# A change to a kernel

A Trainium2 kernel in Tile for eight cores. Each change is traced through the code before it is run; then its result is given, and at the end why.

## The inputs

From the reference program:

~~~python
kernel_name = 'mk_prb_d1_jaxref_r4_67fb46'
~~~

The reference program's inputs, by name, type and shape, before any split over the cores:

~~~text
L0_attn_x: bfloat16 [16, 512, 256]
L0_attn_Wq: bfloat16 [256, 256]
L0_attn_bq: bfloat16 [256]
L0_attn_Wk: bfloat16 [256, 256]
L0_attn_bk: bfloat16 [256]
L0_attn_Wv: bfloat16 [256, 256]
L0_attn_bv: bfloat16 [256]
L0_attn_Wo: bfloat16 [256, 256]
L0_attn_bo: bfloat16 [256]
L0_ffn_gate_weight: bfloat16 [16, 256]
L0_ffn_expert_up: bfloat16 [16, 256, 128]
L0_ffn_expert_down: bfloat16 [16, 128, 256]
L0_ffn_shared_up: bfloat16 [256, 512]
L0_ffn_shared_down: bfloat16 [512, 256]
~~~

## The kernel

This version passes the check below.

~~~python
import contextlib
import numpy as np
import concourse.bass as bass
from concourse import mybir
from concourse.libnrt import (
    PhysicalAddress,
    get_dma_mask_from_physical,
    logical_to_physical_core_id,
)
BF = mybir.dt.bfloat16
F32 = mybir.dt.float32
I32 = mybir.dt.int32
U16 = mybir.dt.uint16
ALU = mybir.AluOpType
ACT = mybir.ActivationFunctionType
AX = mybir.AxisListType
ENG = mybir.EngineType
N_CORES = 8
P = 128
H = 256
NT = 8
NB = 2
TPB = 4
E = 16
I = 128
PIECES = [(t, t + 1) for t in range(NT)]
def input_shard_spec():
    return {"L0_attn_x": (("core_a", "core_b", "hbm"), None, None)}
def _const_bf():
    r = np.zeros((P, 32), dtype=np.float32)
    for c in range(P):
        r[c, (127 - c) // 4] = 16.0 ** ((127 - c) % 4)
    return np.concatenate([np.eye(P, dtype=np.float32), r], axis=1)
def _const_f():
    tagb = (4 * (np.arange(P) // 32) * 0x1111).astype(np.float32)[:, None]
    idx = np.arange(4, dtype=np.float32)
    row = np.concatenate([3.0 - idx, idx]).astype(np.float32)
    bits = np.concatenate([3 - np.arange(4), 7 - np.arange(8)]).astype(np.int32).view(np.float32)
    pos = 1.0 + np.arange(8)[None, :] + 4.0 * np.arange(NT)[:, None]
    row = np.concatenate([row, bits, pos.ravel().astype(np.float32)])
    return np.concatenate([tagb, np.tile(row[None, :], (P, 1))], axis=1).astype(np.float32)
def kernel(tc, ins, outs):
    nc = tc.nc
    out = outs[0]
    x = ins["L0_attn_x"]
    wq, wk, wv, wo = (ins["L0_attn_W" + c] for c in "qkvo")
    bq, bk, bv, bo = (ins["L0_attn_b" + c] for c in "qkvo")
    gate = ins["L0_ffn_gate_weight"]
    eup, edn = ins["L0_ffn_expert_up"], ins["L0_ffn_expert_down"]
    sup, sdn = ins["L0_ffn_shared_up"], ins["L0_ffn_shared_down"]
    cb_arr = _const_bf()
    cf_arr = _const_f()
    cb_d = nc.inline_tensor(cb_arr.astype(mybir.dt.np(BF)))
    cf_d = nc.inline_tensor(cf_arr)
    with contextlib.ExitStack() as es:
        wp = es.enter_context(tc.tile_pool(name="w", bufs=1))
        ap = es.enter_context(tc.tile_pool(name="a", bufs=1))
        rp = es.enter_context(tc.tile_pool(name="r", bufs=2))
        mp = es.enter_context(tc.tile_pool(name="mm", bufs=4, space=bass.MemoryType.PSUM))
        hp = es.enter_context(tc.tile_pool(name="ht", bufs=2, space=bass.MemoryType.PSUM))
        cp = es.enter_context(tc.tile_pool(name="acc", bufs=2, space=bass.MemoryType.PSUM))
        gath = [
            ap.tile([P, N_CORES, t1 - t0, H], BF, name=f"gath{q}") for q, (t0, t1) in enumerate(PIECES)
        ]
        mine = ap.tile([P, NT, H], BF, name="mine")
        cc = es.enter_context(
            tc.collective(
                replica_groups=[list(range(N_CORES))],
                shared_outs=[g[:] for g in gath],
                sems=len(PIECES) + 2,
            )
        )
        es.enter_context(
            tc.manual_schedule(engines={ENG.PE, ENG.Activation, ENG.DVE, ENG.Pool, ENG.SP})
        )
        def mm(shape=(P, 512), dt=F32):
            return mp.tile(list(shape), dt, name="mm", tag="mm")
        def ht(shape=(P, 512), dt=F32):
            return hp.tile(list(shape), dt, name="ht", tag="ht")
        def acc(shape=(P, 512), dt=F32):
            return cp.tile(list(shape), dt, name="acc", tag="acc")
        xin = ap.tile([P, NT, H], BF, name="xin")
        cb = wp.tile([P, P + 32], BF, name="cb")
        cf = wp.tile([P, 21 + 8 * NT], F32, name="cf")
        wqn = wp.tile([P, 2, H], BF, name="wqn")
        wkn = wp.tile([P, 2, H], BF, name="wkn")
        won = wp.tile([P, 2, H], BF, name="won")
        wvn = wp.tile([P, 2, H], BF, name="wvn")
        gn = wp.tile([E, H], BF, name="gn")
        bqv = wp.tile([P, 2, 2], BF, name="bqv")
        brow = wp.tile([P, H], BF, name="brow")
        bob = wp.tile([P, H], BF, name="bob")
        sun = wp.tile([P, 2, 512], BF, name="sun")
        sdw = wp.tile([P, 4, H], BF, name="sdw")
        wu = [wp.tile([P, 4, 512], BF, name=f"wu{k}") for k in range(2)]
        wd = wp.tile([P, 4, 4, H], BF, name="wd")
        def load_x(t0, t1):
            b, n = divmod(t0, TPB)
            nc.sync.dma_start(
                out=xin[:, t0:t1, :],
                in_=x[b].rearrange("(p n) c -> p n c", n=TPB)[:, n : n + t1 - t0, :],
            )
        def load_w(dst, src):
            nc.sync.dma_start(out=dst[:], in_=src.rearrange("(k p) c -> p k c", p=P))
        nc.gpsimd.memset(brow[:], 0.0)
        nc.gpsimd.memset(brow[0:2, :], 1.0)
        nc.gpsimd.dma_start(out=brow[0:1, :], in_=bk[None, :])
        load_x(0, 2)
        nc.sync.dma_start(out=cb[:], in_=cb_d[:, :])
        load_x(2, 4)
        load_w(wkn, wk)
        load_x(4, 8)
        nc.sync.dma_start(out=gn[:], in_=gate[:, :])
        load_w(wqn, wq)
        nc.sync.dma_start(out=bqv[:, 0, :], in_=bq.rearrange("(k p) -> p k", p=P))
        nc.sync.dma_start(out=bqv[:, 1, :], in_=bv.rearrange("(k p) -> p k", p=P))
        nc.sync.dma_start(out=cf[:], in_=cf_d[:, :])
        load_w(won, wo)
        load_w(wvn, wv)
        load_w(sun, sup)
        nc.sync.dma_start(out=bob[:], in_=bo[None, :].to_broadcast([P, H]))
        for k in range(2):
            nc.sync.dma_start(
                out=wu[k][:].rearrange("p b (m i) -> p (b m) i", m=4),
                in_=eup[:, k * P : (k + 1) * P, :].rearrange("e p i -> p e i"),
            )
        load_w(sdw, sdn)
        for g in range(4):
            nc.sync.dma_start(
                out=wd[32 * g : 32 * g + 32].rearrange("r m k c -> r (m k) c"),
                in_=edn[4 * g : 4 * g + 4].rearrange("m (k r) c -> r (m k) c", r=32),
            )
        ident = cb[:, 0:P]
        rmat = cb[:, P : P + 32]
        tagb = cf[:, 0:1]
        lohi = cf[:, 1:9]
        gidx = cf[:, 5:9]
        gbits = cf[:, 9:13].bitcast(I32)
        sbits = cf[:, 13:21].bitcast(I32)
        slotpos = cf[:, 21 : 21 + 8 * NT]
        ones = wp.tile([P, P], BF, name="ones")
        nc.vector.memset(ones[:], 1.0)
        warm = wp.tile([P, 512], BF, name="warm")
        nc.vector.memset(warm[:], 1.0)
        onef = wp.tile([P, 8 * NT], F32, name="onef")
        nc.vector.memset(onef[:], 1.0)
        quad = wp.tile([P, 4, P], BF, name="quad")
        neg1 = wp.tile([P, 1], F32, name="neg1")
        nc.vector.memset(neg1[:], -1.0)
        mhalf = wp.tile([P, 2], F32, name="mhalf")
        nc.gpsimd.memset(mhalf[:], -0.5)
        dmy = wp.tile([P, 1], F32, name="dmy")
        nc.scalar.activation(dmy[:], neg1[:], ACT.Exp)
        wps = acc()
        def fill(n):
            for _ in range(n):
                nc.tensor.matmul(wps[:], ones[:], warm[:], start=True, stop=True)
        fill(7)
        def transpose_w(src, bank):
            ps = bank((P, 2, H), BF)
            for k in range(2):
                for o in range(2):
                    nc.tensor.transpose(
                        ps[:, k, o * P : (o + 1) * P], src[:, o, k * P : (k + 1) * P], ident
                    )
            return ps
        def keep(ps, name, eng, dt=BF):
            dst = wp.tile(list(ps.shape), dt, name=name)
            if eng is nc.vector:
                eng.tensor_copy(dst[:], ps[:])
            else:
                eng.copy(dst[:], ps[:])
            return dst
        st = ap.tile([P, NT, 6], F32, name="st")
        mv = ap.tile([P, NT, 2], F32, name="mv")
        vpe = ap.tile([P, NT], F32, name="vpe")
        rstd = ap.tile([P, NT], F32, name="rstd")
        nmr = ap.tile([P, NT], F32, name="nmr")
        xn = ap.tile([P, NT, H], BF, name="xn")
        xb = ap.tile([P, NT, H], F32, name="xb")
        xT = [ap.tile([P, 2, TPB * P], BF, name=f"xT{b}") for b in range(NB)]
        ke = ap.tile([P, NT, H], BF, name="ke")
        kf = ap.tile([P, NT, H], BF, name="kf")
        kps = {}
        def xTt(t, k):
            b, n = divmod(t, TPB)
            return xT[b][:, k, n * P : (n + 1) * P]
        def stats(p):
            for t in (2 * p, 2 * p + 1):
                nc.vector.bn_stats(st[:, t, :], xin[:, t, :])
            for t in (2 * p, 2 * p + 1):
                nc.vector.bn_aggr(mv[:, t, :], st[:, t, :])
            sl = slice(2 * p, 2 * p + 2)
            nc.gpsimd.tensor_scalar(vpe[:, sl], mv[:, sl, 1], 1e-5, None, ALU.add)
            nc.gpsimd.tensor_tensor(rstd[:, sl], vpe[:, sl], mhalf[:], ALU.pow)
        def shift(p):
            sl = slice(2 * p, 2 * p + 2)
            nc.vector.scalar_tensor_tensor(
                nmr[:, sl], mv[:, sl, 0], -1.0, rstd[:, sl], ALU.mult, ALU.mult
            )
        def apply(t, eng):
            if eng is nc.vector:
                eng.tensor_scalar(
                    xn[:, t, :], xin[:, t, :], mv[:, t, 0:1], rstd[:, t : t + 1],
                    ALU.subtract, ALU.mult,
                )
            else:
                eng.activation(
                    xn[:, t, :], xin[:, t, :], ACT.Identity,
                    bias=nmr[:, t : t + 1], scale=rstd[:, t : t + 1],
                )
        lr = acc((P, NT * E))
        lps = lr[:, 0 : NT * E].rearrange("p (t e) -> p t e", e=E)
        def transpose_x(p):
            tp = ht((P, 2, 2, P), BF)
            b, n0 = divmod(2 * p, TPB)
            for n in range(2):
                for k in range(2):
                    nc.tensor.transpose(
                        tp[:, k, n, :], xn[:, 2 * p + n, k * P : (k + 1) * P], ident
                    )
            xps[p] = tp
        xps = {}
        def copy_xT(p, eng):
            b, n0 = divmod(2 * p, TPB)
            dst = xT[b][:, :, n0 * P : (n0 + 2) * P]
            src = xps[p][:].rearrange("p k n c -> p k (n c)")
            if eng is nc.vector:
                eng.tensor_copy(dst, src)
            else:
                eng.copy(dst, src)
        def logits(p):
            for t in (2 * p, 2 * p + 1):
                for k in range(2):
                    nc.tensor.matmul(
                        lps[:, t, :], xTt(t, k), gT[:, k, 0:E], start=(k == 0), stop=(k == 1)
                    )
        def k_mm(p, n):
            pre = p in kps and p >= 2
            if n == 0 and not pre:
                kps[p] = mm((P, 2, H))
            ps = kps[p]
            for k in range(2):
                nc.tensor.matmul(
                    ps[:, n, :], xTt(2 * p + n, k), wkT[:, k, :],
                    start=(k == 0 and not pre), stop=(k == 1 and pre and n == 1),
                )
            if not pre:
                nc.tensor.matmul(ps[:, n, :], ones[:], brow[:], start=False, stop=True)
        def k_pre(p):
            kps[p] = mm((P, 2, H))
            nc.tensor.matmul(
                kps[p][:].rearrange("p n c -> p (n c)"), ones[:],
                brow[:].unsqueeze(1).to_broadcast([P, 2, H]), start=True, stop=False,
            )
        def k_exp(p):
            nc.scalar.activation(ke[:, 2 * p : 2 * p + 2, :], kps[p][:], ACT.Exp, bias=neg1[:])
        def k_fin(p):
            sl = slice(2 * p, 2 * p + 2)
            nc.vector.scalar_tensor_tensor(
                kf[:, sl, :].rearrange("p n c -> p (n c)"),
                ke[:, sl, :].rearrange("p n c -> p (n c)"), 1.0,
                kps[p][:].rearrange("p n c -> p (n c)"), ALU.min, ALU.max,
            )
        def wvo_mm(hh):
            for k in range(2):
                nc.tensor.matmul(
                    vps[:, hh, :], wvn[:, k, hh * P : (hh + 1) * P], woT[:, k, :],
                    start=(k == 0), stop=(k == 1),
                )
        stats(0)
        stats(1)
        wkp = transpose_w(wkn, mm)
        fill(2)
        gps = ht((P, 2, E), BF)
        for k in range(2):
            nc.tensor.transpose(gps[:, k, :], gn[:, k * P : (k + 1) * P], ident[0:E, 0:E])
        shift(0)
        apply(1, nc.scalar)
        apply(0, nc.vector)
        transpose_x(0)
        wkT = keep(wkp, "wkT", nc.scalar)
        copy_xT(0, nc.scalar)
        gT = keep(gps, "gT", nc.scalar)
        stats(2)
        apply(2, nc.vector)
        stats(3)
        apply(3, nc.vector)
        wqp = transpose_w(wqn, mm)
        k_pre(2)
        k_pre(3)
        k_mm(0, 0)
        transpose_x(1)
        k_mm(0, 1)
        copy_xT(1, nc.scalar)
        logits(0)
        wop = transpose_w(won, acc)
        apply(4, nc.vector)
        apply(5, nc.vector)
        wqT = keep(wqp, "wqT", nc.vector)
        transpose_x(2)
        copy_xT(2, nc.scalar)
        apply(6, nc.vector)
        apply(7, nc.vector)
        woT = keep(wop, "woT", nc.vector)
        k_mm(1, 0)
        k_exp(0)
        transpose_x(3)
        copy_xT(3, nc.vector)
        k_mm(1, 1)
        k_exp(1)
        logits(1)
        logits(2)
        k_mm(2, 0)
        k_mm(2, 1)
        logits(3)
        k_fin(0)
        k_mm(3, 0)
        k_mm(3, 1)
        vps = acc((P, 2, H))
        wvo_mm(0)
        wvo_mm(1)
        T = NT
        ex = ap.tile([P, T * E], F32, name="ex")
        nc.scalar.activation(ex[:], lr[:, 0 : NT * E], ACT.Exp, scale=-1.0)
        e1 = ap.tile([P, T * E], F32, name="e1")
        nc.vector.tensor_scalar(e1[:], ex[:], 1e30, 1.0, ALU.min, ALU.add)
        sc = ap.tile([P, T * E], F32, name="sc")
        nc.vector.reciprocal(sc[:], e1[:])
        bvr = wp.tile([P, 2, P], BF, name="bvr")
        nc.gpsimd.tensor_copy(bvr[:], bqv[:, 1, :].unsqueeze(2).to_broadcast([P, 2, P]))
        bqc = wp.tile([P, 2], F32, name="bqc")
        nc.gpsimd.tensor_copy(bqc[:], bqv[:, 0, :])
        bps = mm((P, H))
        for k in range(2):
            nc.tensor.matmul(bps[:], bvr[:, k, :], woT[:, k, :], start=(k == 0), stop=(k == 1))
        k_exp(2)
        k_exp(3)
        wvo = keep(vps, "wvo", nc.scalar)
        bvo = keep(bps, "bvo", nc.scalar, F32)
        bq1 = wp.tile([P, 2], F32, name="bq1")
        nc.vector.tensor_scalar(bq1[:], bqc[:], 1.0, None, ALU.add)
        k_fin(1)
        s5 = sc[:].rearrange("p (x a b) -> p x a b", a=2, b=2)
        mx = ap.tile([P, T * 4, 2], F32, name="mx")
        u = ap.tile([P, T * 4, 2], F32, name="u")
        nc.vector.tensor_tensor(mx[:], s5[:, :, :, 0], s5[:, :, :, 1], ALU.max)
        nc.vector.tensor_tensor(u[:], s5[:, :, :, 0], s5[:, :, :, 1], ALU.add)
        t1 = ap.tile([P, T * 4], F32, name="t1")
        nc.vector.tensor_tensor(t1[:], mx[:, :, 0], mx[:, :, 1], ALU.add)
        u1 = ap.tile([P, T * 4], F32, name="u1")
        nc.vector.tensor_tensor(u1[:], u[:, :, 0], u[:, :, 1], ALU.max)
        gs = ap.tile([P, T, 4], F32, name="gs")
        nc.vector.tensor_tensor(gs[:].rearrange("p t g -> p (t g)"), t1[:], u1[:], ALU.max)
        k_fin(2)
        gk = ap.tile([P, T, 4], F32, name="gk")
        nc.vector.scalar_tensor_tensor(
            gk[:].bitcast(I32), gs[:].bitcast(I32), -4,
            gbits.unsqueeze(1).to_broadcast([P, T, 4]), ALU.bitwise_and, ALU.bitwise_or,
        )
        gt = ap.tile([P, T, 4, 4], F32, name="gt")
        nc.vector.tensor_tensor(
            gt[:], gk[:].unsqueeze(2).to_broadcast([P, T, 4, 4]),
            gk[:].unsqueeze(3).to_broadcast([P, T, 4, 4]), ALU.is_gt,
        )
        cnt = ap.tile([P, T, 4], F32, name="cnt")
        nc.vector.tensor_reduce(cnt[:], gt[:], AX.X, ALU.add)
        k_fin(3)
        pr = ap.tile([P, T, 2, 4], F32, name="pr")
        for j in range(2):
            nc.vector.scalar_tensor_tensor(
                pr[:, :, j], cnt[:], 1.5,
                lohi[:, 4 * j : 4 * j + 4].unsqueeze(1).to_broadcast([P, T, 4]),
                ALU.is_lt, ALU.mult,
            )
        G = ap.tile([P, T, 2], F32, name="G")
        nc.vector.tensor_reduce(G[:], pr[:], AX.X, ALU.max)
        nc.vector.tensor_scalar(G[:, :, 0], G[:, :, 0], -1.0, 3.0, ALU.mult, ALU.add)
        rr = ap.tile([P, T * 2, 32], BF, name="rr")
        nc.vector.tensor_tensor(
            rr[:],
            rmat.unsqueeze(1).to_broadcast([P, T * 2, 32]),
            G[:].rearrange("p t j -> p (t j)").unsqueeze(2).to_broadcast([P, T * 2, 32]),
            ALU.mult,
        )
        tags = ap.tile([P, T, 2, 32], U16, name="tags")
        def make_tags():
            tps = mm()
            nc.tensor.matmul(
                tps[:], ones[:], rr[:].rearrange("p a q -> p (a q)"), start=True, stop=True
            )
            nc.scalar.activation(
                tags[:].rearrange("p t j q -> p (t j q)"), tps[:], ACT.Identity, bias=tagb
            )
        qT = [ap.tile([P, 2, TPB * P], BF, name=f"qT{b}") for b in range(NB)]
        qps, qes = {}, {}
        def q_mm(i):
            b, o = divmod(i, 2)
            ps = ht() if i < 2 else acc()
            for k in range(2):
                nc.tensor.matmul(
                    ps[:], wqT[:, k, o * P : (o + 1) * P], xT[b][:, k, :], start=(k == 0), stop=(k == 1)
                )
            qps[i] = ps
        def q_exp(i):
            o = i % 2
            qe = rp.tile([P, TPB * P], BF, name="qe", tag="qe", bufs=4)
            nc.scalar.activation(qe[:], qps[i][:], ACT.Exp, bias=bqc[:, o : o + 1])
            qes[i] = ap.tile([P, TPB * P], BF, name=f"qe{i}")
            nc.gpsimd.tensor_scalar(qes[i][:], qe[:], 1.0, None, ALU.min)
        def q_fin(i):
            b, o = divmod(i, 2)
            nc.vector.scalar_tensor_tensor(
                qT[b][:, o, :], qps[i][:], bq1[:, o : o + 1], qes[i][:], ALU.add, ALU.max
            )
        for t in range(T):
            nc.gpsimd.tensor_tensor(xb[:, t, :], xin[:, t, :], bob[:], ALU.add)
        nc.gpsimd.memset(quad[:], 0.0)
        for j in range(4):
            nc.gpsimd.memset(quad[:, j, 32 * j : 32 * j + 32], 1.0)
        for i in range(4):
            q_mm(i)
            q_exp(i)
        hs = [ap.tile([P, 4, TPB * P], BF, name=f"hs{b}") for b in range(NB)]
        def shared_up(b, f):
            ps = mm()
            for k in range(2):
                nc.tensor.matmul(
                    ps[:], sun[:, k, f * P : (f + 1) * P], xT[b][:, k, :],
                    start=(k == 0), stop=(k == 1),
                )
            nc.scalar.activation(hs[b][:, f, :], ps[:], ACT.Silu)
        mt = [ap.tile([P, 2, H + 2], BF, name=f"mt{b}") for b in range(NB)]
        gsbs, kss = {}, {}
        def kv_g(b):
            gp = mm((P, 2, H))
            for hh in range(2):
                for n in range(TPB):
                    t = b * TPB + n
                    nc.tensor.matmul(
                        gp[:, hh, :], xn[:, t, hh * P : (hh + 1) * P], kf[:, t, :],
                        start=(n == 0), stop=(n == TPB - 1),
                    )
            gsb = rp.tile([P, 2, H], BF, name="gsb")
            nc.scalar.copy(gsb[:], gp[:])
            kp = mm((P, 2))
            for dh in range(2):
                for n in range(TPB):
                    t = b * TPB + n
                    nc.tensor.matmul(
                        kp[:, dh : dh + 1], kf[:, t, dh * P : (dh + 1) * P], ones[:, 0:1],
                        start=(n == 0), stop=(n == TPB - 1),
                    )
            ks = rp.tile([P, 2], F32, name="ks")
            nc.scalar.copy(ks[:], kp[:])
            gsbs[b], kss[b] = gsb, ks
        mpss = {}
        def kv_m(b):
            gsb = gsbs[b]
            mps = ht((P, 2, H))
            mpss[b] = mps
            for dh in range(2):
                for k in range(2):
                    nc.tensor.matmul(
                        mps[:, dh, :], gsb[:, k, dh * P : (dh + 1) * P], wvo[:, k, :],
                        start=(k == 0), stop=(k == 1),
                    )
        def kv_fin(b, dh):
            ks, mps = kss[b], mpss[b]
            nc.vector.scalar_tensor_tensor(
                mt[b][:, dh, 0:H], bvo[:], ks[:, dh : dh + 1], mps[:, dh, :], ALU.mult, ALU.add
            )
            if dh == 1:
                nc.vector.tensor_scalar(mt[b][:, :, H], ks[:], 1e-6, None, ALU.add)
        ov = out.rearrange("(r b) (p n) c -> b p r n c", b=NB, n=TPB)
        def own(t):
            b, n = divmod(t, TPB)
            nc.scalar.dma_start(out=ov[b, :, 0, n, :], in_=mine[:, t, :])
        def send(q):
            t0, t1 = PIECES[q]
            b, n0 = divmod(t0, TPB)
            n1 = n0 + t1 - t0
            for arm in tc.SwitchCoreId([ENG.Pool, ENG.SP], n=128):
                lg = arm.logical
                base = lg - lg % N_CORES
                rank = lg % N_CORES
                root = logical_to_physical_core_id(base, 0)
                pa = PhysicalAddress.from_phys(root)
                def mask_of(r):
                    return get_dma_mask_from_physical(logical_to_physical_core_id(base + r, 0), root)
                if rank == 0:
                    if q == 0:
                        cc.wait_entry_barrier(synchronizes=[g[:] for g in gath])
                    incs = sum(bin(mask_of(r)).count("1") for r in range(1, N_CORES))
                    cc.wait_inc(cc.sems[q], incs, acquire=[gath[q][:]])
                    nc.sync.dma_start(
                        out=ov[b, :, 1:N_CORES, n0:n1, :], in_=gath[q][:, 1:N_CORES]
                    )
                else:
                    engines = bin(mask_of(rank)).count("1")
                    done = cc.sems[len(PIECES) + (engines > 8)]
                    cc.remote_dma(
                        gath[q][:, rank], mine[:, t0:t1, :],
                        remote_sem=cc.sems[q], pid=pa.pnc, routing_id=pa.rid,
                        dma_engine_mask=mask_of(rank), local_sem=done,
                    )
                    cc.wait_inc(
                        done, engines, acquire_for_writing=[mine[:, t0:t1, :]],
                        block_collective=(q == len(PIECES) - 1),
                    )
        aps = {}
        def attn(t):
            b, n = divmod(t, TPB)
            ps = mm((P, H + 1))
            for dh in range(2):
                nc.tensor.matmul(
                    ps[:], qT[b][:, dh, n * P : (n + 1) * P], mt[b][:, dh, 0 : H + 1],
                    start=(dh == 0), stop=(dh == 1),
                )
            aps[t] = ps
        def attn_rz(t):
            rz = rp.tile([P, 1], F32, name="rz")
            V.reciprocal(rz[:], aps[t][:, H : H + 1])
            rzs[t] = rz
        rzs = {}
        def turn(t):
            hT = rp.tile([P, 4, P], BF, name="hT", tag="hT", bufs=3)
            ps = ht((P, 4, P), BF)
            for k in range(4):
                nc.tensor.transpose(
                    ps[:, k, :], he[t][:, k, 0:4, :].rearrange("p s r -> p (s r)"), ident
                )
            nc.scalar.copy(hT[:], ps[:])
            hTs[t] = [hT[:, k, :] for k in range(4)]
        def down(t):
            b, n = divmod(t, TPB)
            o = acc((P, H))
            for f in range(4):
                nc.tensor.matmul(
                    o[:], hs[b][:, f, n * P : (n + 1) * P], sdw[:, f, :], start=(f == 0), stop=False
                )
            for k in range(4):
                nc.tensor.matmul_sparse(
                    o[:], hTs[t][k], dtags[:, t, :], wd[:, :, k, :],
                    start=False, stop=(k == 3),
                )
            ops[t] = o
        ops = {}
        def down_last(t):
            b, n = divmod(t, TPB)
            os = [acc((P, P)), mm((P, P))]
            for f in range(4):
                for c in range(2):
                    nc.tensor.matmul(
                        os[c][:], hs[b][:, f, n * P : (n + 1) * P], sdw[:, f, c * P : (c + 1) * P],
                        start=(f == 0), stop=False,
                    )
            for c in range(2):
                for k in range(4):
                    nc.tensor.matmul_sparse(
                        os[c][:], hTs[t][k], dtags[:, t, :], wd[:, :, k, c * P : (c + 1) * P],
                        start=False, stop=(k == 3),
                    )
            for c in range(2):
                sl = slice(c * P, (c + 1) * P)
                V.tensor_tensor(mine[:, t, sl], os[c][:], xb[:, t, sl], ALU.add)
        def final(t):
            V.tensor_tensor(mine[:, t, :], ops[t][:], xb[:, t, :], ALU.add)
        def attn_act(t):
            ctx = rp.tile([P, H], F32, name="ctx", tag="ctx", bufs=4)
            nc.scalar.activation(ctx[:], aps[t][:, 0:H], ACT.Copy, scale=rzs[t][:])
            ctxs[t] = ctx
        ctxs = {}
        def attn_add(t):
            nc.gpsimd.tensor_tensor(xb[:, t, :], ctxs[t][:], xb[:, t, :], ALU.add)
        def attn_dve(t):
            w = P if t == NT - 1 else H
            for c in range(0, H, w):
                V.scalar_tensor_tensor(
                    xb[:, t, c : c + w], aps[t][:, c : c + w], rzs[t][:], xb[:, t, c : c + w],
                    ALU.mult, ALU.add,
                )
        kv_g(0)
        for i in range(2):
            shared_up(0, i)
        kv_g(1)
        for i in range(2, 4):
            shared_up(0, i)
        make_tags()
        for i in range(4):
            shared_up(1, i)
        q_fin(0)
        q_fin(1)
        kv_m(0)
        kv_m(1)
        oh = ap.tile([P, T, 2, 4], F32, name="oh")
        nc.vector.tensor_tensor(
            oh[:],
            G[:].unsqueeze(3).to_broadcast([P, T, 2, 4]),
            gidx.unsqueeze(1).unsqueeze(1).to_broadcast([P, T, 2, 4]),
            ALU.is_equal,
        )
        pj = ap.tile([P, T, 2, 4, 4], F32, name="pj")
        smg = sc[:].rearrange("p (t g m) -> p t m g", g=4, m=4)
        for j in range(2):
            nc.vector.tensor_tensor(
                pj[:, :, j], oh[:, :, j, :].unsqueeze(2).to_broadcast([P, T, 4, 4]), smg, ALU.mult
            )
        c8 = ap.tile([P, T, 8], F32, name="c8")
        nc.vector.tensor_reduce(
            c8[:], pj[:].rearrange("p t j m g -> p t (j m) g"), AX.X, ALU.add
        )
        k8 = ap.tile([P, T, 8], F32, name="k8")
        nc.vector.scalar_tensor_tensor(
            k8[:].bitcast(I32), c8[:].bitcast(I32), -8,
            sbits.unsqueeze(1).to_broadcast([P, T, 8]), ALU.bitwise_and, ALU.bitwise_or,
        )
        top = ap.tile([P, T, 8], F32, name="top")
        for t in range(T):
            nc.vector.max(top[:, t, :], k8[:, t, :])
        msk = ap.tile([P, T, 8], F32, name="msk")
        nc.vector.tensor_tensor(
            msk[:], k8[:], top[:, :, 3:4].to_broadcast([P, T, 8]), ALU.is_ge
        )
        V = nc.vector
        ns = ap.tile([P, T, 8], F32, name="ns")
        wsel = ap.tile([P, T, 8], F32, name="wsel")
        dist = ap.tile([P, T, 8], F32, name="dist")
        ssum = ap.tile([P, T], F32, name="ssum")
        mv_ = ap.tile([P, T, 8], I32, name="mv_")
        odd = ap.tile([P, T, 8], I32, name="odd")
        rs = ap.tile([P, T], F32, name="rs")
        rem = ap.tile([P, T, 8], I32, name="rem")
        cw = ap.tile([P, T, 8], F32, name="cw")
        nxt = ap.tile([P, T, 8], I32, name="nxt")
        eid = ap.tile([P, T, 8], I32, name="eid")
        pk = ap.tile([P, T, 8], I32, name="pk")
        m2 = ap.tile([P, T, 4], I32, name="m2")
        m4 = ap.tile([P, T, 4], I32, name="m4")
        def flat(t_):
            return t_[:].rearrange("p t s -> p (t s)")
        V.tensor_tensor_scan(flat(ns), onef[:], flat(msk), 0.0, ALU.mult, ALU.add)
        V.tensor_tensor(wsel[:], msk[:], k8[:], ALU.mult)
        V.scalar_tensor_tensor(flat(dist), flat(ns), -1.0, slotpos, ALU.mult, ALU.add)
        V.tensor_reduce(ssum[:], top[:, :, 0:4], AX.X, ALU.add)
        V.tensor_tensor(mv_[:], dist[:], msk[:], ALU.mult)
        V.tensor_scalar(ssum[:], ssum[:], 1e-20, None, ALU.add)
        V.tensor_scalar(odd[:], mv_[:], 1, None, ALU.bitwise_and)
        V.reciprocal(rs[:], ssum[:])
        V.scalar_tensor_tensor(rem[:], odd[:], 0, mv_[:], ALU.is_equal, ALU.mult)
        V.tensor_scalar(nxt[:], mv_[:], 6, None, ALU.bitwise_and)
        V.scalar_tensor_tensor(
            cw[:], wsel[:], 2.5, rs[:].unsqueeze(2).to_broadcast([P, T, 8]), ALU.mult, ALU.mult
        )
        V.scalar_tensor_tensor(
            eid[:].rearrange("p t (j m) -> p (t j) m", j=2),
            G[:].rearrange("p t j -> p (t j)").unsqueeze(2).to_broadcast([P, 2 * T, 4]), 4.0,
            gidx.unsqueeze(1).to_broadcast([P, 2 * T, 4]), ALU.mult, ALU.add,
        )
        V.copy_predicated(rem[:, :, 0:6], odd[:, :, 1:7], nxt[:, :, 1:7])
        V.scalar_tensor_tensor(
            flat(pk), flat(cw).bitcast(I32), -16, flat(eid), ALU.bitwise_and, ALU.bitwise_or
        )
        V.tensor_scalar(m2[:], rem[:, :, 2:6], 2, None, ALU.is_equal)
        V.tensor_scalar(m4[:], rem[:, :, 4:8], 4, None, ALU.is_equal)
        steps = [(odd[:, :, 1:7], 6, 1), (m2[:], 4, 2), (m4[:], 4, 4)]
        he, hTs = {}, {}
        def up(t):
            h = rp.tile([P, 4, 8, 32], BF, name="he", tag="he", bufs=NT)
            for j in range(2):
                ps = mm()
                for k in range(2):
                    nc.tensor.matmul_sparse(
                        ps[:], xTt(t, k), tags[:, t, j, :], wu[k][:],
                        start=(k == 0), stop=(k == 1),
                    )
                nc.scalar.activation(
                    h[:, :, 4 * j : 4 * j + 4, :].rearrange("p k m r -> p m k r"),
                    ps[:].rearrange("p (m k r) -> p m k r", m=4, k=4), ACT.Silu,
                )
            he[t] = h
        def compact_step(t, i):
            mask, n, sh = steps[i]
            h = he[t][:].bitcast(I32)
            V.copy_predicated(
                h[:, :, 0:n, :],
                mask[:, t, :].unsqueeze(1).unsqueeze(3).to_broadcast([P, 4, n, 16]),
                h[:, :, sh : sh + n, :],
            )
        def scale_part(t, eng, s0, s1):
            h = he[t]
            w = pk[:, t, s0:s1].bitcast(F32)
            eng.tensor_tensor(
                h[:, :, s0:s1, :], h[:, :, s0:s1, :],
                w.unsqueeze(1).unsqueeze(3).to_broadcast([P, 4, s1 - s0, 32]), ALU.mult,
            )
        def scale(t, eng):
            h = he[t]
            w = pk[:, t, 0:4].bitcast(F32)
            if eng is None:
                nc.gpsimd.tensor_tensor(
                    h[:, :, 0:2, :], h[:, :, 0:2, :],
                    w[:, 0:2].unsqueeze(1).unsqueeze(3).to_broadcast([P, 4, 2, 32]), ALU.mult,
                )
            if eng is nc.scalar or eng is None:
                for s_ in range(2 if eng is None else 0, 4):
                    nc.scalar.activation(h[:, :, s_, :], h[:, :, s_, :], ACT.Copy, scale=w[:, s_ : s_ + 1])
            else:
                eng.tensor_tensor(
                    h[:, :, 0:4, :], h[:, :, 0:4, :],
                    w.unsqueeze(1).unsqueeze(3).to_broadcast([P, 4, 4, 32]), ALU.mult,
                )
        for t in range(5):
            up(t)
        for mask, n, sh in steps:
            V.copy_predicated(pk[:, :, 0:n], mask, pk[:, :, sh : sh + n])
        e4 = ap.tile([P, T, 4], I32, name="e4")
        V.tensor_scalar(e4[:], pk[:, :, 0:4], 15, None, ALU.bitwise_and)
        eb = ap.tile([P, NB, 4, TPB], BF, name="eb")
        V.tensor_copy(
            eb[:].rearrange("p b s n -> p b n s"), e4[:].rearrange("p (b n) s -> p b n s", b=NB)
        )
        rr2 = ap.tile([P, NB, 4, TPB, 32], BF, name="rr2")
        for b in range(NB):
            nc.gpsimd.tensor_tensor(
                rr2[:, b].rearrange("p s n q -> p (s n) q"),
                rmat.unsqueeze(1).to_broadcast([P, 4 * TPB, 32]),
                eb[:, b].rearrange("p s n -> p (s n)").unsqueeze(2).to_broadcast([P, 4 * TPB, 32]),
                ALU.mult,
            )
        dtags = ap.tile([P, T, 32], U16, name="dtags")
        def make_dtags(b):
            tp = mm((P, TPB * 32))
            for s_ in range(4):
                nc.tensor.matmul(
                    tp[:], quad[:, s_, :], rr2[:, b, s_].rearrange("p n q -> p (n q)"),
                    start=(s_ == 0), stop=(s_ == 3),
                )
            nc.scalar.copy(
                dtags[:, b * TPB : (b + 1) * TPB, :].rearrange("p n q -> p (n q)"), tp[:]
            )
        q_fin(2)
        compact_step(0, 0)
        kv_fin(0, 0)
        compact_step(0, 1)
        kv_fin(0, 1)
        compact_step(0, 2)
        compact_step(1, 0)
        scale(0, V)
        compact_step(1, 1)
        compact_step(1, 2)
        scale(1, nc.gpsimd)
        compact_step(2, 0)
        make_dtags(0)
        make_dtags(1)
        turn(0)
        attn(0)
        kv_fin(1, 0)
        attn_rz(0)
        attn_act(0)
        attn_add(0)
        up(5)
        attn(1)
        kv_fin(1, 1)
        compact_step(2, 1)
        compact_step(3, 0)
        attn_rz(1)
        compact_step(2, 2)
        scale(2, nc.gpsimd)
        attn_act(1)
        attn_add(1)
        turn(1)
        down(0)
        final(0)
        send(0)
        q_fin(3)
        compact_step(3, 1)
        compact_step(4, 0)
        compact_step(3, 2)
        scale(3, nc.gpsimd)
        own(0)
        up(6)
        attn(2)
        attn_rz(2)
        compact_step(4, 1)
        turn(2)
        attn_act(2)
        compact_step(4, 2)
        scale(4, nc.gpsimd)
        compact_step(5, 0)
        down(1)
        final(1)
        send(1)
        attn_add(2)
        up(7)
        compact_step(5, 1)
        attn(3)
        attn_rz(3)
        compact_step(6, 0)
        own(1)
        turn(3)
        attn_act(3)
        compact_step(5, 2)
        attn_add(3)
        scale(5, nc.gpsimd)
        down(2)
        final(2)
        send(2)
        turn(4)
        own(2)
        compact_step(6, 1)
        compact_step(7, 0)
        compact_step(6, 2)
        scale(6, None)
        down(3)
        final(3)
        send(3)
        own(3)
        attn(4)
        attn_rz(4)
        compact_step(7, 1)
        attn_dve(4)
        down(4)
        final(4)
        send(4)
        compact_step(7, 2)
        turn(5)
        turn(6)
        attn(5)
        own(4)
        attn_rz(5)
        scale_part(7, V, 0, 2)
        scale_part(7, nc.gpsimd, 2, 4)
        attn_dve(5)
        down(5)
        final(5)
        send(5)
        attn(6)
        turn(7)
        own(5)
        attn_rz(6)
        attn_dve(6)
        down(6)
        final(6)
        send(6)
        attn(7)
        own(6)
        attn_rz(7)
        attn_dve(7)
        down_last(7)
        send(7)
        own(7)
~~~

## The check

Each version is built for the chip and then run in the instruction-level simulator with its race detector on. The run must end, and the outputs must be finite and agree with the reference within bounds. A version can fail by a data race, a semaphore race, a deadlock, NaN or inf, wrong values, a read of memory that it has not written, or a refusal by the build. The simulator fills memory that was never written with NaN and refuses most reads of bytes that still belong to an earlier tile. Tile gives a tile its slot at its first write; tiles of one tag take their slots in the order in which the code first writes them, while other ready work may be reordered; a deadlock over slots is found when the kernel is built. The race detector takes semaphore waits and drains, with what follows from them, as order. Queue order serves between TensorE's matmuls and transposes, except in the row-tile case below; on another engine it does not order a compute instruction's write after an earlier compute instruction's read, whatever the distance. It also counts as data races, when nothing orders them, two engines on one PSUM bank and 32-partition quadrant, reads included; two matmuls from different row tiles of one tiling mode into one bank and quadrant; and two Pool instructions in which different Q7 cores both read or both write the same 16 partitions, the cores being counted from each operand's start partition. A wait on an engine's compute instruction covers its earlier compute instructions. Most reads of SBUF or PSUM bytes last written under another tensor's name are refused, padding included.

## Change 1, to the kernel above

~~~diff
--- before.py
+++ after.py
@@ -147,8 +147,6 @@
         quad = wp.tile([P, 4, P], BF, name="quad")
         neg1 = wp.tile([P, 1], F32, name="neg1")
         nc.vector.memset(neg1[:], -1.0)
-        mhalf = wp.tile([P, 2], F32, name="mhalf")
-        nc.gpsimd.memset(mhalf[:], -0.5)
         dmy = wp.tile([P, 1], F32, name="dmy")
         nc.scalar.activation(dmy[:], neg1[:], ACT.Exp)
         wps = acc()
@@ -173,7 +171,6 @@
             return dst
         st = ap.tile([P, NT, 6], F32, name="st")
         mv = ap.tile([P, NT, 2], F32, name="mv")
-        vpe = ap.tile([P, NT], F32, name="vpe")
         rstd = ap.tile([P, NT], F32, name="rstd")
         nmr = ap.tile([P, NT], F32, name="nmr")
         xn = ap.tile([P, NT, H], BF, name="xn")
@@ -191,8 +188,7 @@
             for t in (2 * p, 2 * p + 1):
                 nc.vector.bn_aggr(mv[:, t, :], st[:, t, :])
             sl = slice(2 * p, 2 * p + 2)
-            nc.gpsimd.tensor_scalar(vpe[:, sl], mv[:, sl, 1], 1e-5, None, ALU.add)
-            nc.gpsimd.tensor_tensor(rstd[:, sl], vpe[:, sl], mhalf[:], ALU.pow)
+            nc.gpsimd.tensor_scalar(rstd[:, sl], mv[:, sl, 1], 1e-5, -0.5, ALU.add, ALU.pow)
         def shift(p):
             sl = slice(2 * p, 2 * p + 2)
             nc.vector.scalar_tensor_tensor(
@@ -746,7 +742,7 @@
         kv_fin(0, 1)
         compact_step(0, 2)
         compact_step(1, 0)
-        scale(0, V)
+        scale(0, nc.gpsimd)
         compact_step(1, 1)
         compact_step(1, 2)
         scale(1, nc.gpsimd)
@@ -818,8 +814,8 @@
         own(3)
         attn(4)
         attn_rz(4)
+        attn_dve(4)
         compact_step(7, 1)
-        attn_dve(4)
         down(4)
         final(4)
         send(4)
~~~

### Trace

1. The diff, hunk by hunk.
 - Hunk 1 deletes the tile `mhalf` ([P, 2] F32) and its `nc.gpsimd.memset`.
 - Hunk 2 deletes the tile `vpe` ([P, 8] F32).
 - Hunk 3 fuses two Pool instructions in `stats` into one `tensor_scalar` with ops add and pow, writing `rstd[:, sl]`.
 - Hunk 4 moves `scale(0, ...)` from Vector to Pool; it touches `he[0]` and `pk`.
 - Hunk 5 puts `attn_dve(4)` ahead of `compact_step(7, 1)` on Vector; it touches `xb[:, 4]`, `aps[4]`, `rzs[4]` and `he[7]`.
 - No PSUM tag, collective semaphore or DMA changes.

2. Hunks 1 and 2: does a reader of either name survive? `vpe` was read only by the deleted pow line, and `mhalf` only there too. `neg1` and `dmy`, on the neighbouring lines, stay. SBUF shrinks. No dangling name remains.

3. Hunk 3, values: `nc.gpsimd.tensor_scalar(rstd[:, sl], mv[:, sl, 1], 1e-5, -0.5, ALU.add, ALU.pow)`.
 - The argument order agrees with `nc.vector.tensor_scalar(e1[:], ex[:], 1e30, 1.0, ALU.min, ALU.add)`: two scalars, then two ops.
 - For p=0, sl is 0:2; for p=1, 2:4; for p=3, 6:8. Input is [128, 2] with step 2 and output is [128, 2].
 - The value is (var + 1e-5) to the power -0.5, the same function as the removed pair. Var is nonnegative, so the base is at least 1e-5 and no NaN arises.

4. Hunk 3, legality: may Pool run pow as the second op of a scalar instruction?
 - Both operands are SBUF and F32, so the PSUM ban on this engine does not bite.
 - Pow as an ALU op on Pool was already issued by the removed `tensor_tensor`, and the add with an immediate by the removed `tensor_scalar`. The fused form with two immediates is the only new thing.
 - The Trainium skill does not say whether pow is restricted in that form. No printed line refuses it, yet none of the other Pool calls uses two ops. This stays a residual risk of a build refusal.

5. Hunk 3, order: `mv` is written by Vector `bn_aggr` for both tiles before the Pool read, a cross-engine dependency on tracked tiles. `rstd` is then read by `shift(0)` and `apply` on Vector and by `apply(1, nc.scalar)` on Activation, each a tracked read of the same name. The four slices are disjoint, so no rewrite occurs. The removed Pool-to-Pool hop through `vpe` also takes away one hazard. Closed.

6. Hunk 4, the branch: with `eng` equal to `nc.gpsimd`, the tests `eng is None` and `eng is nc.scalar` both fail, so the last `else` runs `eng.tensor_tensor` over [128, 4, 4, 32]: bf16 `h`, F32 view of `pk[:, 0, 0:4]`. `scale(1, nc.gpsimd)` issues the same shapes. All operands are SBUF and start at partition 0, so core k works on partitions 16k to 16k+15 in every operand.

7. Hunk 4, order: who writes the inputs, and who reads the result?
 - `he[0]` is written by Activation in `up(0)`, then by Vector in three `compact_step(0, i)`, all traced before it. `pk` is finished by the Vector loop over `steps`.
 - The reader is `turn(0)` on TensorE, traced later.
 - Could Vector's next step collide? `compact_step(1, 1)` writes `he[1]`, a separate slot since `he` has `bufs=NT`, that is 8 for 8 tiles. Not a collision.
 - Could the queues cycle? Pool holds the two `rr2` ops, `scale(0)`, `scale(1)`, then `attn_add(0)`. `scale(0)` waits on Vector's `compact_step(0, 2)`, which needs only `up(0)`, `odd`, `m2`, `m4` and earlier Vector work. `kv_fin(0, 0)` ahead of it needs `kv_m(0)` from TensorE, traced before `turn(0)`. No edge returns to Pool, so no cycle.

8. Hunk 5: Vector now issues `attn_rz(4)`, `attn_dve(4)`, `compact_step(7, 1)`, `final(4)`.
 - The skill's Vector page warns that a [P,1] scalar read right after its write is stale without a semaphore. `rz` to `attn_dve` is now adjacent, but it is a dependency Tile tracks and gives a semaphore; `attn_rz(6)` then `attn_dve(6)` is the same adjacency.
 - `attn_dve(4)` with w=256 runs once, reading `aps[4]` written by `attn(4)` and updating `xb[:, 4]`, which `final(4)` reads.
 - `compact_step(7, 1)` still follows `compact_step(7, 0)` and precedes `compact_step(7, 2)`.
 - The `mm` slot of `aps[4]` is released sooner, not later.

9. Weighing: arithmetic, synchronisation and slot order come out equivalent. The riskiest new access is the Pool add-then-pow into `rstd`; its ordering is closed by the tracked `bn_aggr` write of `mv`, and only its acceptance by the build is not shown by a line. The forecast is a pass, with a build refusal as the main alternative.

Verdict before the run: it passes the check (chance of passing: 77 in 100).

### Result

The version was refused by the build.

~~~text
AssertionError: tensor_scalar on nc.gpsimd: op0=add and op1=pow must each be one of bypass, add, subtract, mult, max, min, is_equal, is_gt, is_ge, is_le, is_lt, the Pool engine's TENSOR_SCALAR op set (neuron-cc: NCC_IXCG966 "Instruction engine check failed (Pool)"; a bit-vector op pair is a Vector-engine-only form there, NCC_IBIR766). not_equal and the bit-vector ops run on nc.vector.tensor_scalar; divide, pow, mod and abs_max on neither engine's tensor_scalar
~~~

## Trying a fix

The build refuses `tensor_scalar` on `nc.gpsimd` with op0=add and op1=pow. Add is in the printed op set, pow is not, and the message rules pow out on Vector's `tensor_scalar` too. The fused line in `stats`, reached first by `stats(0)`, set this off; step 4 left that form open as a risk. The removed pair kept add alone in `tensor_scalar` and ran pow as a Pool `tensor_tensor`, which the starting kernel shows is accepted. One repair supplies that form and its [P, 2] exponent operand `mhalf`. The sum can sit in `rstd`, so `vpe` stays deleted. The other Pool `tensor_scalar`, in `q_exp`, uses min, which is in the set. Hunks 4 and 5 issue no pow and stay.

~~~diff
--- before.py
+++ after.py
@@ -148,4 +148,6 @@
         neg1 = wp.tile([P, 1], F32, name="neg1")
         nc.vector.memset(neg1[:], -1.0)
+        mhalf = wp.tile([P, 2], F32, name="mhalf")
+        nc.gpsimd.memset(mhalf[:], -0.5)
         dmy = wp.tile([P, 1], F32, name="dmy")
         nc.scalar.activation(dmy[:], neg1[:], ACT.Exp)
@@ -189,5 +191,6 @@
                 nc.vector.bn_aggr(mv[:, t, :], st[:, t, :])
             sl = slice(2 * p, 2 * p + 2)
-            nc.gpsimd.tensor_scalar(rstd[:, sl], mv[:, sl, 1], 1e-5, -0.5, ALU.add, ALU.pow)
+            nc.gpsimd.tensor_scalar(rstd[:, sl], mv[:, sl, 1], 1e-5, None, ALU.add)
+            nc.gpsimd.tensor_tensor(rstd[:, sl], rstd[:, sl], mhalf[:], ALU.pow)
         def shift(p):
             sl = slice(2 * p, 2 * p + 2)
~~~

Both Pool forms now match lines of the passing kernel, so the refusal should go. The new risk is the in-place pow on `rstd[:, sl]`: each element is read before its own write, as in `attn_add`, and both instructions start at partition 0, so each Q7 core keeps its 16 partitions. Readers wait for the later write. SBUF regains only 8 bytes of data per partition. A second fault in hunk 4 or 5 could still show; none is visible. Chance of passing: 92 in 100.

The patched version passed the check.

The run confirms that pow in the fused `tensor_scalar` was the fault and that the in-place pair into `rstd` is accepted; the patched version was not run on a chip. The patch cures the fault for the check. It gives up the fusion and the removal of `mhalf`, and keeps `vpe` deleted. Putting `vpe` back between the two instructions would also do. Hunks 4 and 5 passed together, and neither was tested alone.

## Why change 1 failed

The rule comes from the build's assertion: acceptance of an ALU op belongs to the instruction and the engine together. It concerns the form alone, so dtype, shape, slots and order play no part. Before the change, these lines were protected because the exponent was held in a tensor, which let pow run through `tensor_tensor`, while `tensor_scalar` on Pool carried the add alone.

On a chip. The build refuses this version, so no program exists and nothing reaches a chip.

The trace in hindsight. Step 4 asked the right question of the right line, but its weighing went wrong. It leaned on "Pow as an ALU op on Pool was already issued by the removed `tensor_tensor`", which carries permission from one instruction to another. Its "The fused form with two immediates is the only new thing" is false: pow inside a `tensor_scalar` was new as well. The printed code held a hint: a constant exponent of -0.5 was spread into a [P, 2] tile just to feed `tensor_tensor`, while the neighbouring add took an immediate. The exact op list is not printed in the code.

The same step's "none of the other Pool calls uses two ops" is true, but the refusal is over pow and not over the count of ops: the message allows two ops when each is in the set. Step 7's "three `compact_step(0, i)`, all traced before it" holds. Step 8's "is now adjacent" is true of tile 4: in the kernel before the change `compact_step(7, 1)` stood between `attn_rz(4)` and `attn_dve(4)`. Step 7's "No edge returns to Pool" is too wide: `q_fin(2)`, ahead of `compact_step(0, 2)` on Vector, reads `qes[2]`, which Pool wrote. That Pool work is issued before `scale(0)`, so there is still no cycle. The patched version keeps the moves of steps 6 to 8 and passes, so the check found no fault in them together.

To carry over. When an ALU op moves to another instruction, as when two Pool instructions are fused into one `tensor_scalar`, check each op against the op set of that instruction on that engine; pow accepted by `tensor_tensor` on Pool says nothing about `tensor_scalar`.
